# A change to a kernel

A Trainium2 kernel in Tile for eight cores. Each change is traced through the code before it is run; then its result is given, and at the end why.

## The inputs

From the reference program:

~~~python
kernel_name = 'mk_decoder_preln_d1_seqx_r4_79855b'
~~~

The reference program's inputs, by name, type and shape, before any split over the cores:

~~~text
x: bfloat16 [16, 128, 256]
ctx_1024: bfloat16 [16, 128, 256]
L0_attn_Wq: bfloat16 [256, 1024]
L0_attn_Wk: bfloat16 [256, 1024]
L0_attn_Wv: bfloat16 [256, 1024]
L0_attn_Wg: bfloat16 [256, 1024]
L0_attn_Wo: bfloat16 [1024, 256]
L0_xattn_W: bfloat16 [256, 256]
L0_ffn_gate_w: bfloat16 [8, 256]
L0_ffn_down_w: bfloat16 [8, 64, 256]
L0_ffn_down_b: bfloat16 [8, 64]
L0_ffn_up_w: bfloat16 [8, 256, 64]
L0_ffn_up_b: bfloat16 [8, 256]
~~~

## The kernel

This version passes the check below. Lines that stand in the diff are not repeated here, as marked.

~~~python
import numpy as np
from concourse import bass, mybir
F32 = mybir.dt.float32
BF16 = mybir.dt.bfloat16
ACT = mybir.ActivationFunctionType
ALU = mybir.AluOpType
AX = mybir.AxisListType
CORES = ("core_a", "core_b", "hbm")
T = 128
D = 256
# ... lines 11 to 48 stand in the diff
    V, S, P, G, SY = nc.vector, nc.scalar, nc.tensor, nc.gpsimd, nc.sync
    out = outs[0]
    cb_np, cf_np = _consts()
    cb_d = nc.inline_tensor(cb_np, name="cbconst")
    cf_d = nc.inline_tensor(cf_np, name="cfconst")
    import contextlib
    with contextlib.ExitStack() as ctx:
        sb = ctx.enter_context(tc.sbuf_pool(name="sb", bufs=1))
        wk = ctx.enter_context(tc.sbuf_pool(name="wk", bufs=2))
        pp = ctx.enter_context(tc.psum_pool(name="pp", bufs=2))
        pl = ctx.enter_context(tc.psum_pool(name="pl", bufs=2))
        po = ctx.enter_context(tc.psum_pool(name="po", bufs=2))
        def ps(pool, shape, dt=F32, name="t"):
            return pool.tile(shape, dt, name=name, tag="x")
# ... lines 63 to 80 stand in the diff
        SY.dma_start(out=dw[:], in_=ins["L0_ffn_down_w"].rearrange("(i e) c d -> (e c) i d", e=2))
        uw = sb.tile([128, 2, E, 64], BF16, name="uw")
        for c in range(2):
# ... lines 84 to 130 stand in the diff
                P.transpose(pt[:, c, :], src[:, c * 128 : (c + 1) * 128], ident)
            copy(dst, pt[:])
        vcopy = lambda o, i: V.tensor_copy(o, i)
        scopy = lambda o, i: S.copy(o, i)
        wz = sb.tile([128, 512], BF16, name="wz")
        V.memset(wz[:], 0.0)
# ... lines 137 to 164 stand in the diff
                h = hq * 4 + hi
# ... lines 166 to 363 stand in the diff
            for sc in range(2):
                P.matmul(p[:], xn2T[:, sc, :], M[:, sc, b * 128 : b * 128 + 128], start=(sc == 0), stop=(sc == 1))
            nm = wk.tile([128, 1], F32, name="nm", tag="nm")
            V.tensor_reduce(nm[:], p[:], AX.X, ALU.max, negate=True)
            al = wk.tile([128, 128], BF16, name="al", tag="al")
            ssum = wk.tile([128, 1], F32, name="ssum", tag="ssum")
            S.activation(al[:], p[:], ACT.Exp, bias=nm[:], accum_out=ssum[:])
            rsum = wk.tile([128, 1], F32, name="rsum", tag="rsum")
            V.reciprocal(rsum[:], ssum[:])
            pt = ps(pp, [128, 128], BF16, "pta")
            P.transpose(pt[:], al[:], ident)
            alT = wk.tile([128, 128], BF16, name="alT", tag="alT")
            V.tensor_copy(alT[:], pt[:])
            p = ps(pl, [128, D], F32, "pxo")
# ... lines 378 to 391 stand in the diff
            pooled = wk.tile([128, 2], F32, name="pooled", tag="pooled")
            V.tensor_copy(pooled[:], pq[:])
# ... lines 394 to 448 stand in the diff
~~~

## The check

Each version is built for the chip and then run in the instruction-level simulator with its race detector on. The run must end, and the outputs must be finite and agree with the reference within bounds. A version can fail by a data race, a semaphore race, a deadlock, NaN or inf, wrong values, a read of memory that it has not written, or a refusal by the build. The simulator fills memory that was never written with NaN and refuses most reads of bytes that still belong to an earlier tile. Tile gives a tile its slot at its first write; tiles of one tag take their slots in the order in which the code first writes them, while other ready work may be reordered; a deadlock over slots is found when the kernel is built.

## Change 1, to the kernel above

~~~diff
--- before.py
+++ after.py
@@ -11,38 +11,27 @@
 H = 8
 E = 8
 NB = 2
-WARM = 7
+WARM = 12
 LEVELS = [1, 2, 4, 8, 16, 32, 64]
 def input_shard_spec():
     return {"x": (CORES, None, None), "ctx_1024": (CORES, None, None)}
 def _consts():
     ident = np.eye(128, dtype=np.float32)
-    s = np.arange(128)
+    p = np.arange(128)
+    diag = (p[:, None] % 32 == np.arange(32)[None, :]).astype(np.float32)
     masks = []
-    for h in LEVELS[:4]:
-        tcomp = [t for t in range(128) if (t // h) % 2 == 1]
-        m = np.zeros((128, 64), np.float32)
-        for j, t in enumerate(tcomp):
-            lo = (t // h - 1) * h
-            m[lo : lo + h, j] = 1.0
-        masks.append(m)
-    masks = np.concatenate(masks, axis=1)
-    ind = np.zeros((128, 7), np.float32)
-    for j in range(4):
-        ind[32 * j : 32 * j + 16, 3 + j] = 1.0
-    ind[:64, 0] = 1.0
-    ind[0:32, 1] = 1.0
-    ind[64:96, 2] = 1.0
+    for h in LEVELS[:5]:
+        tcomp = np.array([t for t in range(32) if (t // h) % 2 == 1])
+        masks.append(((p[:, None] % 32) // h == tcomp[None, :] // h - 1).astype(np.float32))
     sel = np.zeros((128, 5, 8), np.float32)
-    for p in range(128):
+    for q in range(128):
         for i in range(4):
-            sel[p, i, 2 * i + p // 64] = 1.0
-        if p < 8:
-            sel[p, 4, p] = 1.0
-    iota = np.tile(np.arange(8, dtype=np.float32), (128, 1))
+            sel[q, i, 2 * i + q // 64] = 1.0
+        if q < 8:
+            sel[q, 4, q] = 1.0
     import ml_dtypes
-    cb = np.concatenate([ident, masks], axis=1).astype(ml_dtypes.bfloat16)
-    cf = np.concatenate([ind, sel.reshape(128, 40), iota], axis=1).astype(np.float32)
+    cb = np.concatenate([ident, diag] + masks, axis=1).astype(ml_dtypes.bfloat16)
+    cf = sel.reshape(128, 40).astype(np.float32)
     return cb, cf
 def kernel(tc, ins, outs):
     nc = tc.nc
@@ -63,18 +52,17 @@
         S.preload_act_table(ACT.Sigmoid)
         x_sb = sb.tile([128, NB, D], BF16, name="x_sb")
         SY.dma_start(out=x_sb[:], in_=ins["x"].rearrange("b t d -> t b d"))
-        cb = sb.tile([128, 128 + 256], BF16, name="cb")
+        cb = sb.tile([128, cb_np.shape[1]], BF16, name="cb")
         S.dma_start(out=cb[:], in_=cb_d[:, :])
-        cf = sb.tile([128, 7 + 40 + 8], F32, name="cf")
-        S.dma_start(out=cf[:], in_=cf_d[:, :])
+        cf = sb.tile([128, cf_np.shape[1]], F32, name="cf")
         W = {}
         for n in ("Wg", "Wk", "Wq", "Wv"):
             W[n] = sb.tile([128, 2, H * 128], BF16, name=n)
             SY.dma_start(out=W[n][:], in_=ins["L0_attn_" + n].rearrange("(c p) n -> p c n", p=128))
         ctx_sb = sb.tile([128, NB, D], BF16, name="ctx_sb")
-        S.dma_start(out=ctx_sb[:], in_=ins["ctx_1024"].rearrange("b t d -> t b d"))
+        SY.dma_start(out=ctx_sb[:], in_=ins["ctx_1024"].rearrange("b t d -> t b d"))
         xw_sb = sb.tile([128, 2, D], BF16, name="xw_sb")
-        S.dma_start(out=xw_sb[:], in_=ins["L0_xattn_W"].rearrange("(c p) d -> p c d", p=128))
+        SY.dma_start(out=xw_sb[:], in_=ins["L0_xattn_W"].rearrange("(c p) d -> p c d", p=128))
         Wo = sb.tile([128, H, D], BF16, name="Wo")
         SY.dma_start(out=Wo[:], in_=ins["L0_attn_Wo"].rearrange("(h p) d -> p h d", p=128))
         dw = sb.tile([128, 4, D], BF16, name="dw")
@@ -84,47 +72,22 @@
             SY.dma_start(out=uw[:, c], in_=ins["L0_ffn_up_w"][:, c * 128 : (c + 1) * 128, :].rearrange("e p c -> p e c"))
         gw = sb.tile([8, D], BF16, name="gw")
         SY.dma_start(out=gw[:], in_=ins["L0_ffn_gate_w"][:, :])
+        SY.dma_start(out=cf[:], in_=cf_d[:, :])
         db = sb.tile([128, 4], BF16, name="db")
         SY.dma_start(out=db[:], in_=ins["L0_ffn_down_b"].rearrange("(i e) c -> (e c) i", e=2), allow_slow_non_contiguous=True)
         ub = sb.tile([128, D], BF16, name="ub")
         G.memset(ub[:], 0.0)
         SY.dma_start(out=ub[0:8, :], in_=ins["L0_ffn_up_b"][:, :])
         ident = cb[:, 0:128]
-        mask = lambda i: cb[:, 128 + 64 * i : 192 + 64 * i]
-        sel = cf[:, 7:47].rearrange("p (i e) -> p i e", e=8)
-        iota = cf[:, 47:55]
+        dmask = cb[:, 128:160]
+        mask = lambda i: cb[:, 160 + 16 * i : 176 + 16 * i].bitcast(mybir.dt.uint16)
+        sel = cf[:, 0:40].rearrange("p (i e) -> p i e", e=8)
         ones_b = sb.tile([128, 1], BF16, name="ones_b")
         G.memset(ones_b[:], 1.0)
         mean_f = sb.tile([128, 1], F32, name="mean_f")
         G.memset(mean_f[:], 1.0 / 128)
         mhalf = sb.tile([128, 8], F32, name="mhalf")
         G.memset(mhalf[:], -0.5)
-        econst = sb.tile([128, 8], F32, name="econst")
-        G.memset(econst[:], float(np.e))
-        def layernorm_stats(srcs, mvs):
-            for b, src in enumerate(srcs):
-                st = wk.tile([128, 6], F32, name="st", tag=f"st{b}")
-                V.bn_stats(st[:], src)
-                V.bn_aggr(mvs[:, b, :], st[:])
-        def rstd_of(mvs):
-            ve = wk.tile([128, NB], F32, name="ve2", tag="ve2")
-            V.tensor_scalar(ve[:], mvs[:, :, 1], 1e-5, None, ALU.add)
-            rs = wk.tile([128, NB], F32, name="rs2", tag="rs2")
-            G.tensor_tensor(rs[:], ve[:], mhalf[:, 0:NB], ALU.pow)
-            return rs
-        def layernorm(src, b, out_bf=None, out_f=None):
-            st = wk.tile([128, 6], F32, name="st", tag=f"st{b}")
-            V.bn_stats(st[:], src)
-            mv = wk.tile([128, 2], F32, name="mv", tag=f"mv{b}")
-            V.bn_aggr(mv[:], st[:])
-            ve = wk.tile([128, 1], F32, name="ve", tag=f"ve{b}")
-            V.tensor_scalar(ve[:], mv[:, 1:2], 1e-5, None, ALU.add)
-            rs = wk.tile([128, 1], F32, name="rs", tag=f"rs{b}")
-            G.tensor_tensor(rs[:], ve[:], mhalf[:, 0:1], ALU.pow)
-            if out_bf is not None:
-                V.tensor_scalar(out_bf, src, mv[:, 0:1], rs[:], ALU.subtract, ALU.mult)
-            if out_f is not None:
-                V.tensor_scalar(out_f, src, mv[:, 0:1], rs[:], ALU.subtract, ALU.mult)
         def transpose2(src, dst, copy):
             pt = ps(pp, [128, 2, 128], BF16, "pt")
             for c in range(2):
@@ -137,28 +100,38 @@
         for i in range(WARM):
             p = ps(pp, [128, 512], F32, "pwarm")
             P.matmul(p[:], wz[:, 0:128], wz[:], start=True, stop=True)
+        B = []
+        for b in range(NB):
+            d = {}
+            for n in ("qT", "qP", "kT", "kP", "aB", "sqk", "sqq"):
+                d[n] = sb.tile([128, 2, 128, 4], BF16, name=f"{n}{b}")
+            d["vS"] = sb.tile([128, H, 128], BF16, name=f"vS{b}")
+            d["sml"] = sb.tile([128, H, 32], BF16, name=f"sml{b}")
+            d["sm32"] = sb.tile([128, H, 32], BF16, name=f"sm32_{b}")
+            d["sm64"] = sb.tile([128, H, 64], BF16, name=f"sm64_{b}")
+            G.memset(d["sm64"][64:128], 0.0)
+            d["rq"] = sb.tile([128, H, 128], BF16, name=f"rq{b}")
+            d["oT"] = sb.tile([128, H, 128], BF16, name=f"oT{b}")
+            B.append(d)
+        def rstd(mv, tag, n):
+            ve = wk.tile([128, n], F32, name="ve", tag=f"ve{tag}")
+            V.tensor_scalar(ve[:], mv, 1e-5, None, ALU.add)
+            rs = wk.tile([128, n], F32, name="rs", tag=f"rs{tag}")
+            G.tensor_tensor(rs[:], ve[:], mhalf[:, 0:n], ALU.pow)
+            return rs
         xnT = []
         mvs = wk.tile([128, NB, 2], F32, name="mvs", tag="mvs")
-        layernorm_stats([x_sb[:, b, :] for b in range(NB)], mvs)
-        rs1 = rstd_of(mvs)
+        for b in range(NB):
+            st = wk.tile([128, 6], F32, name="st", tag=f"st{b}")
+            V.bn_stats(st[:], x_sb[:, b, :])
+            V.bn_aggr(mvs[:, b, :], st[:])
+        rs1 = rstd(mvs[:, :, 1], "a", NB)
         for b in range(NB):
             xn = wk.tile([128, D], BF16, name="xn", tag="xn")
             V.tensor_scalar(xn[:], x_sb[:, b, :], mvs[:, b, 0:1], rs1[:, b : b + 1], ALU.subtract, ALU.mult)
             t = sb.tile([128, 2, 128], BF16, name=f"xnT{b}")
             transpose2(xn, t[:], vcopy if b else scopy)
             xnT.append(t)
-        B = []
-        for b in range(NB):
-            d = {}
-            for n in ("qT", "qP", "kT", "kP", "aB", "sqk", "sqq"):
-                d[n] = sb.tile([128, 2, 128, 4], BF16, name=f"{n}{b}")
-            d["aF"] = sb.tile([128, 2, 128, 4], F32, name=f"aF{b}")
-            d["vS"] = sb.tile([128, H, 128], BF16, name=f"vS{b}")
-            d["sm"] = {h: sb.tile([128, H, 64], BF16, name=f"sm{b}_{h}") for h in LEVELS}
-            d["smd"] = sb.tile([128, H, 128], BF16, name=f"smd{b}")
-            d["rq"] = sb.tile([128, H, 128], BF16, name=f"rq{b}")
-            d["oT"] = sb.tile([128, H, 128], BF16, name=f"oT{b}")
-            B.append(d)
         def proj(b, hq, wname, pool, tag):
             p = pool.tile([128, 4, 128], F32, name="pj", tag=tag)
             for hi in range(4):
@@ -166,198 +139,207 @@
                 for c in range(2):
                     P.matmul(p[:, hi, :], W[wname][:, c, h * 128 : (h + 1) * 128], xnT[b][:, c, :], start=(c == 0), stop=(c == 1))
             return p
-        def tree(b, E):
+        def proj_g(b):
+            for hq in range(2):
+                p = proj(b, hq, "Wg", pp, "x")
+                S.activation(B[b]["aB"][:, hq].rearrange("p t i -> p i t"), p[:], ACT.Sigmoid)
+        def proj_k(b):
+            d = B[b]
+            for hq in range(2):
+                p = proj(b, hq, "Wk", po, "x0")
+                S.copy(d["kT"][:, hq].rearrange("p t i -> p i t"), p[:])
+            G.tensor_copy(d["kP"][:, :, 1::2, :], d["kT"][:, :, 1::2, :])
+        def proj_q(b):
+            d = B[b]
+            for hq in range(2):
+                p = proj(b, hq, "Wq", po, "x1")
+                (S.copy if b else V.tensor_copy)(d["qT"][:, hq].rearrange("p t i -> p i t"), p[:])
+        def tree(b):
             d = B[b]
             Tb = {1: d["aB"]}
-            prev = d["aF"]
+            prev = d["aB"]
             n = 128
             for h in (2, 4, 8, 16, 32):
                 n //= 2
-                tf = sb.tile([128, 2, n, 4], F32, name=f"tf{b}_{h}")
+                tb = sb.tile([128, 2, n, 4], BF16, name=f"tb{b}_{h}")
                 pv = prev[:].rearrange("p g (n two) i -> p (g n) two i", two=2)
-                E.tensor_tensor(tf[:].rearrange("p g n i -> p (g n) i"), pv[:, :, 0, :], pv[:, :, 1, :], ALU.mult)
-                tb = sb.tile([128, 2, n, 4], BF16, name=f"tb{b}_{h}")
-                E.tensor_copy(tb[:], tf[:])
+                V.tensor_tensor(tb[:].rearrange("p g n i -> p (g n) i"), pv[:, :, 0, :], pv[:, :, 1, :], ALU.mult)
                 Tb[h] = tb
-                prev = tf
+                prev = tb
             d["Tb"] = Tb
-        for b in range(NB):
-            d = B[b]
-            for hq in range(2):
-                p = proj(b, hq, "Wg", pp, "x")
-                S.activation(d["aF"][:, hq].rearrange("p t i -> p i t"), p[:], ACT.Sigmoid)
-                V.tensor_copy(d["aB"][:, hq], d["aF"][:, hq])
-        for b in range(NB):
-            d = B[b]
-            for hq in range(2):
-                p = proj(b, hq, "Wk", po, "x0")
-                S.copy(d["kT"][:, hq].rearrange("p t i -> p i t"), p[:])
-                S.copy(d["kP"][:, hq, 1::2, :].rearrange("p t i -> p i t"), p[:, :, 1::2])
-        for b in range(NB):
-            d = B[b]
-            for hq in range(2):
-                p = proj(b, hq, "Wq", po, "x1")
-                (S.copy if b else V.tensor_copy)(d["qT"][:, hq].rearrange("p t i -> p i t"), p[:])
-            tree(b, G if b else V)
-        def level_update(b, li):
-            d = B[b]
-            if li == 0:
-                V.tensor_tensor(d["qP"][:], d["qT"][:], d["aB"][:], ALU.mult)
-                return
-            ho = LEVELS[li - 1]
-            nblk = 64 // ho
-            Tv = d["Tb"][ho][:].rearrange("p g (n two) i -> p (g n) two i", two=2)
-            qv = d["qP"][:].rearrange("p g (n two r) i -> p (g n) two r i", two=2, r=ho)
-            kv = d["kP"][:].rearrange("p g (n two r) i -> p (g n) two r i", two=2, r=ho)
-            ks = d["kT"][:].rearrange("p g (n two r) i -> p (g n) two r i", two=2, r=ho) if ho == 1 else kv
-            shp = [128, 2 * nblk, ho, 4]
-            if ho == 32:
-                qv, kv, Tq = qv[:, 1::2], kv[:, 0::2], Tv[:, 1::2]
-                ks = kv
-                Tv = Tv[:, 0::2]
-                shp[1] = 2
-            else:
-                Tq = Tv
-            V.tensor_tensor(kv[:, :, 0], ks[:, :, 0], Tv[:, :, 1].unsqueeze(2).to_broadcast(shp), ALU.mult)
-            V.tensor_tensor(qv[:, :, 1], qv[:, :, 1], Tq[:, :, 0].unsqueeze(2).to_broadcast(shp), ALU.mult)
-        def level_scores(b, li):
-            d = B[b]
-            h = LEVELS[li]
-            p = ps(pl, [128, H, 64], F32, "pa")
-            for hh in range(H):
-                g, i = hh // 4, hh % 4
-                rhs = d["qP"][:, g].rearrange("p (n two r) i -> p n two r i", two=2, r=h)[:, :, 1, :, i]
-                P.matmul(p[:, hh, :], d["kP" if li else "kT"][:, g, :, i], rhs, start=True, stop=True)
-            s = d["sm"][h]
-            if h == 64:
-                S.activation(s[:], p[:], ACT.Copy, scale=cf[:, 0:1])
-            elif h >= 16:
-                o = 1 if h == 32 else 3
-                for j in range(64 // h):
-                    S.activation(s[:, :, h * j : h * j + h], p[:, :, h * j : h * j + h], ACT.Copy, scale=cf[:, o + j : o + 1 + j])
-            else:
-                V.tensor_tensor(s[:], p[:], mask(li).unsqueeze(1).to_broadcast([128, H, 64]), ALU.mult)
-        def level_out(b, li):
-            d = B[b]
-            for n in range(2):
-                if li < 0:
-                    d[f"po{n}"] = po.tile([128, 4, 128], F32, name=f"po{b}{n}", tag=f"x{n}")
-                p = d[f"po{n}"]
-                for hi in range(4):
-                    hh = n * 4 + hi
-                    if li < 0:
-                        P.matmul(p[:, hi, :], d["vS"][:, hh, :], d["smd"][:, hh, :], start=(hi == 0), stop=False, skip_group_check=True)
-                    else:
-                        h = LEVELS[li]
-                        o = p[:, hi, :].rearrange("p (n two r) -> p n two r", two=2, r=h)[:, :, 1, :]
-                        P.matmul(o, d["vS"][:, hh, :], d["sm"][h][:, hh, :].rearrange("p (n r) -> p n r", r=h), start=False, stop=(h == 64), skip_group_check=True)
-        for b in range(NB):
-            d = B[b]
-            level_update(b, 0)
-            for n in range(2):
-                p = ps(pl, [128, 4, 128], F32, "pd")
-                for hi in range(4):
-                    P.matmul(p[:, hi, :], d["kT"][:, n, :, hi], d["qT"][:, n, :, hi], start=True, stop=True)
-                V.tensor_tensor(d["smd"][:, n * 4 : n * 4 + 4, :], p[:], ident.unsqueeze(1).to_broadcast([128, 4, 128]), ALU.mult)
-            G.tensor_tensor(d["sqk"][:], d["kT"][:], d["kT"][:], ALU.mult)
-            level_scores(b, 0)
-        for b in range(NB):
-            d = B[b]
-            G.tensor_tensor(d["sqq"][:], d["qT"][:], d["qT"][:], ALU.mult)
-        for b in range(NB):
-            level_update(b, 1)
-            level_scores(b, 1)
-        for b in range(NB):
-            d = B[b]
-            pn = ps(pp, [128, 2, 8], F32, "pn")
-            for i, sq in enumerate((d["sqk"], d["sqq"])):
-                for h in range(H):
-                    P.matmul(pn[:, i, h : h + 1], sq[:, h // 4, :, h % 4], ones_b[:], start=True, stop=True)
-            nn = wk.tile([128, 2, 8], F32, name="nn", tag="nn")
+        def squares(b, src, dst):
+            d = B[b]
+            G.tensor_tensor(d[dst][:], d[src][:], d[src][:], ALU.mult)
+        def norm(b, key):
+            d = B[b]
+            sq = d["sq" + key]
+            pn = ps(pp, [128, 8], F32, "pn")
+            for h in range(H):
+                P.matmul(pn[:, h : h + 1], sq[:, h // 4, :, h % 4], ones_b[:], start=True, stop=True)
+            nn = wk.tile([128, 8], F32, name="nn", tag="nn")
             V.tensor_scalar(nn[:], pn[:], 1e-24, None, ALU.max)
-            ns = wk.tile([128, 2, 8], F32, name="ns", tag="ns")
+            ns = wk.tile([128, 8], F32, name="ns", tag="ns")
             S.activation(ns[:], nn[:], ACT.Sqrt)
-            rn = wk.tile([128, 2, 8], F32, name="rn", tag="rn")
+            rn = wk.tile([128, 8], F32, name="rn" + key, tag="rn" + key)
             V.reciprocal(rn[:], ns[:])
-            rqb = wk.tile([128, 8], BF16, name="rqb", tag="rqb")
-            V.tensor_copy(rqb[:], rn[:, 1])
-            d["rn"], d["rqb"] = rn, rqb
-        for b in range(NB):
-            level_update(b, 2)
-            level_scores(b, 2)
-        for b in range(NB):
-            d = B[b]
+            return rn
+        def vproj(b):
+            d = B[b]
+            rn = norm(b, "k")
             for n in range(2):
                 p = ps(pp, [128, 4, 128], F32, "pv")
                 for c in range(2):
                     P.matmul(p[:].rearrange("p h d -> p (h d)"), xnT[b][:, c, :], W["Wv"][:, c, n * 512 : (n + 1) * 512], start=(c == 0), stop=(c == 1))
                 for hi in range(4):
-                    S.activation(d["vS"][:, n * 4 + hi, :], p[:, hi, :], ACT.Copy, scale=d["rn"][:, 0, n * 4 + hi : n * 4 + hi + 1])
-        for li in (3, 4, 5, 6):
-            for b in range(NB):
-                level_update(b, li)
-                level_scores(b, li)
-                if li == 3:
-                    level_out(b, -1)
-                    level_out(b, 0)
-                elif li == 4:
-                    level_out(b, 1)
-                    level_out(b, 2)
-                elif li == 5:
-                    d = B[b]
-                    for n in range(2):
-                        p = ps(pp, [128, 4, 128], F32, "pr")
-                        for hi in range(4):
-                            h = n * 4 + hi
-                            P.matmul(p[:, hi, :], d["rqb"][:, h : h + 1].to_broadcast([128, 128]), ident, start=True, stop=True)
-                        S.copy(d["rq"][:, n * 4 : n * 4 + 4, :], p[:])
-                    level_out(b, 3)
-                    level_out(b, 4)
-        x1s = []
-        for b in range(NB):
-            d = B[b]
-            level_out(b, 5)
-            level_out(b, 6)
+                    hh = n * 4 + hi
+                    S.activation(d["vS"][:, hh, :], p[:, hi, :], ACT.Copy, scale=rn[:, hh : hh + 1])
+        def qnorm(b):
+            d = B[b]
+            rn = norm(b, "q")
+            rqb = wk.tile([128, 8], BF16, name="rqb", tag="rqb")
+            V.tensor_copy(rqb[:], rn[:])
             for n in range(2):
-                V.tensor_tensor(d["oT"][:, n * 4 : n * 4 + 4, :], d[f"po{n}"][:], d["rq"][:, n * 4 : n * 4 + 4, :], ALU.mult)
+                p = ps(pp, [128, 4, 128], F32, "pr")
+                for hi in range(4):
+                    h = n * 4 + hi
+                    P.matmul(p[:, hi, :], rqb[:, h : h + 1].to_broadcast([128, 128]), ident, start=True, stop=True)
+                S.copy(d["rq"][:, n * 4 : n * 4 + 4, :], p[:])
+        def level_update(b, li):
+            d = B[b]
+            if li == 0:
+                V.tensor_tensor(d["qP"][:], d["qT"][:], d["aB"][:], ALU.mult)
+                return
+            ho = LEVELS[li - 1]
+            nb = 64 // ho
+            Tv = d["Tb"][ho][:].rearrange("p g (n two) i -> p g n two i", two=2)
+            qv = d["qP"][:].rearrange("p g (n two r) i -> p g n two r i", two=2, r=ho)
+            kv = d["kP"][:].rearrange("p g (n two r) i -> p g n two r i", two=2, r=ho)
+            ks = d["kT"][:].rearrange("p g (n two r) i -> p g n two r i", two=2, r=ho) if ho == 1 else kv
+            k0, k1, q0, q1 = 0, nb, 0, nb
+            if ho == 16:
+                k1, q0 = 3, 1
+            elif ho == 32:
+                k1, q0 = 1, 1
+            def upd(dst, src, tv, lo, hi):
+                if lo == 0 and hi == nb:
+                    f = lambda a: a.rearrange("p g n r i -> p (g n) r i")
+                    V.tensor_tensor(f(dst), f(src), tv.rearrange("p g n i -> p (g n) i").unsqueeze(2).to_broadcast([128, 2 * nb, ho, 4]), ALU.mult)
+                elif hi - lo == 1:
+                    V.tensor_tensor(dst[:, :, lo], src[:, :, lo], tv[:, :, lo].unsqueeze(2).to_broadcast([128, 2, ho, 4]), ALU.mult)
+                else:
+                    for g in range(2):
+                        V.tensor_tensor(dst[:, g, lo:hi], src[:, g, lo:hi], tv[:, g, lo:hi].unsqueeze(2).to_broadcast([128, hi - lo, ho, 4]), ALU.mult)
+            upd(kv[:, :, :, 0], ks[:, :, :, 0], Tv[:, :, :, 1], k0, k1)
+            upd(qv[:, :, :, 1], qv[:, :, :, 1], Tv[:, :, :, 0], q0, q1)
+        def diag(b):
+            d = B[b]
+            p = ps(pl, [128, H, 32], F32, "pd")
+            for hh in range(H):
+                for j in range(4):
+                    P.matmul(p[32 * j : 32 * j + 32, hh, :], d["kT"][:, hh // 4, 32 * j : 32 * j + 32, hh % 4], d["qT"][:, hh // 4, 32 * j : 32 * j + 32, hh % 4], start=True, stop=True, skip_group_check=True)
+            V.tensor_tensor(d["sml"][:], p[:], dmask.unsqueeze(1).to_broadcast([128, H, 32]), ALU.mult)
+        def level_scores(b, li):
+            d = B[b]
+            h = LEVELS[li]
+            kk = d["kP" if li else "kT"]
+            if h <= 16:
+                p = ps(pl, [128, H, 16], F32, "pa")
+                nq = 16 // h
+                for hh in range(H):
+                    g, i = hh // 4, hh % 4
+                    qv = d["qP"][:, g].rearrange("p (n two r) i -> p n two r i", two=2, r=h)
+                    for j in range(4):
+                        P.matmul(p[32 * j : 32 * j + 32, hh, :], kk[:, g, 32 * j : 32 * j + 32, i], qv[:, nq * j : nq * j + nq, 1, :, i], start=True, stop=True, skip_group_check=True)
+                o = d["sml"][:].rearrange("p hh (n two r) -> p hh n two r", two=2, r=h)[:, :, :, 1, :]
+                m = mask(li).rearrange("p (n r) -> p n r", r=h).unsqueeze(1).to_broadcast([128, H, nq, h])
+                V.copy_predicated(o, m, p[:].rearrange("p hh (n r) -> p hh n r", r=h))
+            elif h == 32:
+                p = ps(pl, [128, H, 32], F32, "pb")
+                for hh in range(H):
+                    g, i = hh // 4, hh % 4
+                    for j in (0, 2):
+                        P.matmul(p[32 * j : 32 * j + 32, hh, :], kk[:, g, 32 * j : 32 * j + 32, i], d["qP"][:, g, 32 * j + 32 : 32 * j + 64, i], start=True, stop=True, skip_group_check=True)
+                for j in (0, 2):
+                    S.copy(d["sm32"][32 * j : 32 * j + 32], p[32 * j : 32 * j + 32])
+            else:
+                p = ps(pl, [64, H, 64], F32, "pc")
+                for hh in range(H):
+                    g, i = hh // 4, hh % 4
+                    P.matmul(p[:, hh, :], kk[:, g, 0:64, i], d["qP"][:, g, 64:128, i], start=True, stop=True, skip_group_check=True)
+                S.copy(d["sm64"][0:64], p[:])
+        def out_local(b):
+            d = B[b]
+            for n in range(2):
+                d[f"po{n}"] = po.tile([128, H, 64], F32, name=f"po{b}{n}", tag=f"x{n}")
+            for j in (0, 2, 1, 3):
+                o = d[f"po{j // 2}"]
+                c = 32 * (j % 2)
+                for hh in range(H):
+                    P.matmul(o[:, hh, c : c + 32], d["vS"][32 * j : 32 * j + 32, hh, :], d["sml"][32 * j : 32 * j + 32, hh, :], start=(j % 2 == 0 and hh == 0), stop=False, skip_group_check=True)
+        def out_32(b):
+            d = B[b]
+            for j in (0, 2):
+                o = d[f"po{j // 2}"]
+                for hh in range(H):
+                    P.matmul(o[:, hh, 32:64], d["vS"][32 * j : 32 * j + 32, hh, :], d["sm32"][32 * j : 32 * j + 32, hh, :], start=False, stop=(j == 0), skip_group_check=True)
+        def out_64(b):
+            d = B[b]
+            for hh in range(H):
+                P.matmul(d["po1"][:, hh, :], d["vS"][:, hh, :], d["sm64"][:, hh, :], start=False, stop=True, skip_group_check=True)
+        x1s = [None] * NB
+        def finish_attn(b):
+            d = B[b]
+            for n in range(2):
+                V.tensor_tensor(d["oT"][:, :, n * 64 : n * 64 + 64], d[f"po{n}"][:], d["rq"][:, :, n * 64 : n * 64 + 64], ALU.mult)
             pw = ps(pl, [128, D], F32, "pw")
             for h in range(H):
                 P.matmul(pw[:], d["oT"][:, h, :], Wo[:, h, :], start=(h == 0), stop=(h == H - 1))
             x1 = sb.tile([128, D], F32, name=f"x1_{b}")
             V.tensor_tensor(x1[:], pw[:], x_sb[:, b, :], ALU.add)
-            x1s.append(x1)
+            x1s[b] = x1
         def tr4(srcs, dst, copy):
             pt = ps(pp, [128, 4, 128], BF16, "ptw")
             for i, s in enumerate(srcs):
                 P.transpose(pt[:, i, :], s, ident)
             copy(dst, pt[:, 0 : len(srcs), :])
         xwT = sb.tile([128, 2, 2, 128], BF16, name="xwT")
-        tr4([xw_sb[:, sc, dc * 128 : dc * 128 + 128] for dc in range(2) for sc in range(2)], xwT[:].rearrange("p a b s -> p (a b) s"), scopy)
         ctxT = sb.tile([128, 2, NB, 128], BF16, name="ctxT")
-        tr4([ctx_sb[:, b, dc * 128 : dc * 128 + 128] for dc in range(2) for b in range(NB)], ctxT[:].rearrange("p a b s -> p (a b) s"), scopy)
         dwT = sb.tile([128, 2, 4, 128], BF16, name="dwT")
-        for dc in range(2):
-            tr4([dw[:, i, dc * 128 : dc * 128 + 128] for i in range(4)], dwT[:, dc], scopy)
         uwT = sb.tile([128, 4, D], BF16, name="uwT")
-        for dc in range(2):
-            tr4([uw[:, dc].rearrange("p e c -> p (e c)")[:, i * 128 : i * 128 + 128] for i in range(4)], uwT[:, :, dc * 128 : dc * 128 + 128], scopy)
         gwT = sb.tile([128, 2, 8], F32, name="gwT")
-        pt = ps(pp, [128, 2, 8], BF16, "ptg")
-        for dc in range(2):
-            P.transpose(pt[:, dc, :], gw[:, dc * 128 : dc * 128 + 128], cb[0:8, 0:8])
-        V.tensor_copy(gwT[:], pt[:])
         M = sb.tile([128, 2, NB * 128], BF16, name="M")
-        for sc in range(2):
-            p = ps(pp, [128, NB * 128], F32, "pM")
+        def prep_x():
+            tr4([xw_sb[:, sc, dc * 128 : dc * 128 + 128] for dc in range(2) for sc in range(2)], xwT[:].rearrange("p a b s -> p (a b) s"), scopy)
+            tr4([ctx_sb[:, b, dc * 128 : dc * 128 + 128] for dc in range(2) for b in range(NB)], ctxT[:].rearrange("p a b s -> p (a b) s"), scopy)
+            for sc in range(2):
+                p = ps(pp, [128, NB * 128], F32, "pM")
+                for dc in range(2):
+                    P.matmul(p[:], xwT[:, dc, sc, :], ctxT[:, dc].rearrange("p b t -> p (b t)"), start=(dc == 0), stop=(dc == 1))
+                S.copy(M[:, sc, :], p[:])
+        def prep_f():
             for dc in range(2):
-                P.matmul(p[:], xwT[:, dc, sc, :], ctxT[:, dc].rearrange("p b t -> p (b t)"), start=(dc == 0), stop=(dc == 1))
-            S.copy(M[:, sc, :], p[:])
+                tr4([dw[:, i, dc * 128 : dc * 128 + 128] for i in range(4)], dwT[:, dc], scopy)
+            for dc in range(2):
+                tr4([uw[:, dc].rearrange("p e c -> p (e c)")[:, i * 128 : i * 128 + 128] for i in range(4)], uwT[:, :, dc * 128 : dc * 128 + 128], scopy)
+            pt = ps(pp, [128, 2, 8], BF16, "ptg")
+            for dc in range(2):
+                P.transpose(pt[:, dc, :], gw[:, dc * 128 : dc * 128 + 128], cb[0:8, 0:8])
+            S.copy(gwT[:], pt[:])
         mine = sb.tile([128, NB, D], BF16, name="mine")
-        every = sb.tile([128, 8, NB, D], BF16, name="every")
-        x2s = []
-        for b in range(NB):
+        every = sb.tile([128, NB, 8, D], BF16, name="every")
+        x2s = [None] * NB
+        def layernorm(src, b, out_bf, out_f=None):
+            st = wk.tile([128, 6], F32, name="st", tag=f"st{b}")
+            V.bn_stats(st[:], src)
+            mv = wk.tile([128, 2], F32, name="mv", tag=f"mv{b}")
+            V.bn_aggr(mv[:], st[:])
+            rs = rstd(mv[:, 1:2], b, 1)
+            V.tensor_scalar(out_bf, src, mv[:, 0:1], rs[:], ALU.subtract, ALU.mult)
+            if out_f is not None:
+                V.tensor_scalar(out_f, src, mv[:, 0:1], rs[:], ALU.subtract, ALU.mult)
+        def xattn(b):
             xn2 = wk.tile([128, D], BF16, name="xn2", tag="xn2")
-            layernorm(x1s[b][:], b, out_bf=xn2[:])
+            layernorm(x1s[b][:], b, xn2[:])
             xn2T = wk.tile([128, 2, 128], BF16, name="xn2T", tag="xn2T")
             transpose2(xn2, xn2T[:], vcopy)
             p = ps(pl, [128, 128], F32, "psc")
@@ -378,14 +360,12 @@
             P.matmul(p[:], alT[:], ctx_sb[:, b, :], start=True, stop=True)
             x2 = sb.tile([128, D], F32, name=f"x2_{b}")
             V.scalar_tensor_tensor(x2[:], p[:], rsum[:], x1s[b][:], ALU.mult, ALU.add)
-            x2s.append(x2)
-        for b in range(NB):
+            x2s[b] = x2
+        def experts(b):
             x2 = x2s[b]
             xn3 = wk.tile([128, D], BF16, name="xn3", tag="xn3")
             xn3f = wk.tile([128, D], F32, name="xn3f", tag="xn3f")
-            layernorm(x2[:], b, out_bf=xn3[:], out_f=xn3f[:])
-            xn3T = wk.tile([128, 2, 128], BF16, name="xn3T", tag="xn3T")
-            transpose2(xn3, xn3T[:], vcopy)
+            layernorm(x2[:], b, xn3[:], xn3f[:])
             pq = ps(pp, [128, 2], F32, "ppool")
             for dc in range(2):
                 P.matmul(pq[:, dc : dc + 1], xn3f[:, dc * 128 : dc * 128 + 128], mean_f[:], start=True, stop=True)
@@ -394,55 +374,105 @@
             pg = ps(pp, [128, 8], F32, "pgate")
             for dc in range(2):
                 P.matmul(pg[:], pooled[:, dc : dc + 1].to_broadcast([128, 128]), gwT[:, dc, :], start=(dc == 0), stop=(dc == 1))
-            nmx = wk.tile([128, 1], F32, name="nmx", tag="nmx")
-            V.tensor_reduce(nmx[:], pg[:], AX.X, ALU.max, negate=True)
-            gl = wk.tile([128, 8], F32, name="gl", tag="gl")
-            V.tensor_scalar(gl[:], pg[:], nmx[:], None, ALU.add)
-            ge = wk.tile([128, 8], F32, name="ge", tag="ge")
-            G.tensor_tensor(ge[:], econst[:], gl[:], ALU.pow)
-            gs = wk.tile([128, 1], F32, name="gs", tag="gs")
-            V.tensor_reduce(gs[:], ge[:], AX.X, ALU.add)
-            gr = wk.tile([128, 1], F32, name="gr", tag="gr")
-            V.reciprocal(gr[:], gs[:])
-            gg = wk.tile([128, 8], F32, name="gg", tag="gg")
-            V.tensor_scalar(gg[:], ge[:], gr[:], None, ALU.mult)
-            m8 = wk.tile([128, 8], F32, name="m8", tag="m8")
-            V.max(m8[:], gg[:])
-            V.memset(m8[:, 2:8], -1.0)
-            left = wk.tile([128, 8], F32, name="left", tag="left")
-            V.match_replace(left[:], m8[:], gg[:], 0.0)
-            top = wk.tile([128, 8], F32, name="top", tag="top")
-            tsum = wk.tile([128, 1], F32, name="tsum", tag="tsum")
-            V.scalar_tensor_tensor(top[:], gg[:], 0.0, left[:], ALU.add, ALU.subtract, accum_out=tsum[:])
-            te = wk.tile([128, 1], F32, name="te", tag="te")
-            V.tensor_scalar(te[:], tsum[:], 1e-8, None, ALU.add)
-            tr = wk.tile([128, 1], F32, name="tr", tag="tr")
-            V.reciprocal(tr[:], te[:])
-            wsl = wk.tile([128, 5, 8], F32, name="wsl", tag="wsl")
-            V.scalar_tensor_tensor(wsl[:], top[:].unsqueeze(1).to_broadcast([128, 5, 8]), tr[:], sel, ALU.mult, ALU.mult)
-            wp = wk.tile([128, 5], F32, name="wp", tag="wp")
-            V.tensor_reduce(wp[:], wsl[:], AX.X, ALU.add)
-            wpb = wk.tile([128, 1], BF16, name="wpb", tag="wpb")
-            V.tensor_copy(wpb[:], wp[:, 4:5])
+            xn3T = wk.tile([128, 2, 128], BF16, name="xn3T", tag="xn3T")
+            transpose2(xn3, xn3T[:], vcopy)
             ph = ps(pl, [128, 4, 128], F32, "ph")
             for i in range(4):
                 for dc in range(2):
                     P.matmul(ph[:, i, :], dwT[:, dc, i, :], xn3T[:, dc, :], start=(dc == 0), stop=(dc == 1))
+            lg = wk.tile([128, 16], F32, name="lg", tag="lg")
+            V.memset(lg[:, 8:16], -3.0e38)
+            V.tensor_copy(lg[:, 0:8], pg[:])
+            m8 = wk.tile([128, 8], F32, name="m8", tag="m8")
+            V.max(m8[:], lg[:, 0:8])
+            nh = wk.tile([128, 1], F32, name="nh", tag="nh")
+            V.tensor_scalar(nh[:], m8[:, 0:1], -0.5, None, ALU.mult)
+            tu = wk.tile([128, 8], F32, name="tu", tag="tu")
+            S.activation(tu[:], lg[:, 0:8], ACT.Tanh, bias=nh[:], scale=0.5)
+            V.memset(m8[:, 2:8], -3.0e38)
+            left = wk.tile([128, 16], F32, name="left", tag="left")
+            V.match_replace(left[:], m8[:], lg[:], -3.2e38)
+            chosen = wk.tile([128, 8], F32, name="chosen", tag="chosen")
+            V.tensor_scalar(chosen[:], left[:, 0:8], -3.1e38, None, ALU.is_lt)
             hg = wk.tile([128, 4, 128], BF16, name="hg", tag="hg")
             for i in range(4):
                 S.activation(hg[:, i, :], ph[:, i, :], ACT.Gelu, bias=db[:, i : i + 1])
+            den = wk.tile([128, 8], F32, name="den", tag="den")
+            V.tensor_scalar(den[:], tu[:], -1.0, 1.0, ALU.mult, ALU.add)
+            rden = wk.tile([128, 8], F32, name="rden", tag="rden")
+            V.reciprocal(rden[:], den[:])
+            eall = wk.tile([128, 8], F32, name="eall", tag="eall")
+            esum = wk.tile([128, 1], F32, name="esum", tag="esum")
+            V.scalar_tensor_tensor(eall[:], tu[:], 1.0, rden[:], ALU.add, ALU.mult, accum_out=esum[:])
+            etop = wk.tile([128, 8], F32, name="etop", tag="etop")
+            tsum = wk.tile([128, 1], F32, name="tsum", tag="tsum")
+            V.scalar_tensor_tensor(etop[:], eall[:], 0.0, chosen[:], ALU.add, ALU.mult, accum_out=tsum[:])
+            wsl = wk.tile([128, 5, 8], F32, name="wsl", tag="wsl")
+            V.tensor_tensor(wsl[:], etop[:].unsqueeze(1).to_broadcast([128, 5, 8]), sel, ALU.mult)
+            te = wk.tile([128, 1], F32, name="te", tag="te")
+            V.scalar_tensor_tensor(te[:], esum[:], 1e-8, tsum[:], ALU.mult, ALU.add)
+            wp = wk.tile([128, 5], F32, name="wp", tag="wp")
+            V.tensor_reduce(wp[:], wsl[:], AX.X, ALU.add)
+            tr = wk.tile([128, 1], F32, name="tr", tag="tr")
+            V.reciprocal(tr[:], te[:])
             hw = wk.tile([128, 4, 128], BF16, name="hw", tag="hw")
             for i in range(4):
                 V.tensor_scalar(hw[:, i, :], hg[:, i, :], wp[:, i : i + 1], None, ALU.mult)
+            wpb = wk.tile([128, 1], BF16, name="wpb", tag="wpb")
+            V.tensor_copy(wpb[:], wp[:, 4:5])
             pf = ps(pl, [128, D], F32, "pf")
-            P.matmul(pf[:], wpb[:].to_broadcast([128, 128]), ub[:], start=True, stop=False)
             for i in range(4):
-                P.matmul(pf[:], hw[:, i, :], uwT[:, i, :], start=False, stop=(i == 3))
-            V.tensor_tensor(mine[:, b, :], pf[:], x2[:], ALU.add)
-        with tc.collective(replica_groups=[list(range(8))], shared_outs=[every[:]], sems=1) as cc:
-            (recv,) = cc.sems
-            cc.remote_dma_broadcast_einops(
-                every[:].rearrange("p r b d -> p r (b d)"), mine[:].rearrange("p b d -> p (b d)"), remote_sem=recv, repeat="R p f -> S p R f"
-            )
-            cc.wait_inc(recv, 16, acquire=[every[:]])
-        SY.dma_start(out=out.rearrange("(r b) t d -> t r b d", b=NB), in_=every[:])
+                P.matmul(pf[:], hw[:, i, :], uwT[:, i, :], start=(i == 0), stop=False)
+            P.matmul(pf[:], wpb[:].to_broadcast([128, 128]), ub[:], start=False, stop=True)
+            V.scalar_tensor_tensor(mine[:, b, :], pf[:], tr[:], x2[:], ALU.mult, ALU.add)
+        proj_g(0)
+        proj_g(1)
+        proj_k(0)
+        tree(0)
+        proj_q(0)
+        proj_k(1)
+        tree(1)
+        proj_q(1)
+        for b in range(NB):
+            squares(b, "kT", "sqk")
+        for b in range(NB):
+            squares(b, "qT", "sqq")
+        for b in range(NB):
+            level_update(b, 0)
+            diag(b)
+            level_scores(b, 0)
+        for li in (1, 2):
+            for b in range(NB):
+                level_update(b, li)
+                level_scores(b, li)
+        for b in range(NB):
+            vproj(b)
+        for li in (3, 4):
+            for b in range(NB):
+                level_update(b, li)
+                level_scores(b, li)
+        for b in range(NB):
+            level_update(b, 5)
+            level_scores(b, 5)
+            out_local(b)
+            qnorm(b)
+        prep_x()
+        for b in range(NB):
+            level_update(b, 6)
+            level_scores(b, 6)
+            out_32(b)
+            out_64(b)
+        for b in range(NB):
+            finish_attn(b)
+        xattn(0)
+        prep_f()
+        xattn(1)
+        experts(0)
+        experts(1)
+        with tc.collective(replica_groups=[list(range(8))], shared_outs=[every[:]], sems=NB) as cc:
+            for b in range(NB):
+                cc.remote_dma_broadcast_einops(every[:, b], mine[:, b, :], remote_sem=cc.sems[b], repeat="R p f -> S p R f")
+            for b in range(NB):
+                cc.wait_inc(cc.sems[b], 16, acquire=[every[:, b]])
+        for b in range(NB):
+            SY.dma_start(out=out.rearrange("(r b) t d -> b t r d", b=NB)[b], in_=every[:, b])
~~~

### Trace

1. Hunks, in diff order.
 - Constants: `WARM` is 12. `cb` becomes ident, `diag` and five 16-column masks. `cf` becomes `sel` only.
 - Loads: `cf`, `ctx_sb` and `xw_sb` move to the SY queue. `econst`, `iota` and the old layernorm helpers go.
 - Buffers: `aF`, `sm` and `smd` go; `sml`, `sm32` and `sm64` come.
 - Projections and tree: `kP` odd columns are copied by G, and the tree is bf16.
 - Attention: 32-token blocks, `copy_predicated`, and `po{n}` as `[128, H, 64]` split by token half.
 - Tail: the gate uses Tanh, normalisation moves after `pf`, `every` becomes `[128, NB, 8, D]`, and there are two broadcasts on two semaphores.

2. Constant widths: 128 + 32 + 5·16 = 240. `dmask` is 128:160 and mask 4 is 224:240, so all are inside. `cf` is 40 wide and `sel` reads 0:40. `cf` is loaded before its only reader, `wsl`. No printed line uses `iota`, `econst` or `ind` any more.

3. PSUM space: `pp` has 2 banks, `pl` has 2, and `po` has tags x0 and x1 at 2 each, 8 in all. `po{n}` is 8·64·4 = 2048 bytes, one bank; `pc` is the same size. SBUF shrinks, since `aF`, the `tf` tiles, seven `sm` and `smd` go.

4. Is `kP` complete before level 1? G writes `kP[:, :, 1::2, :]`. `level_update(b, 1)` has ho = 1, nb = 64, and writes the even tokens from `kT`. Level 0 reads `kT`. Complete.

5. Update shapes.
 - ho = 1: the n step is 8 elements and 64·8 = 512, the g step, so `(g n)` merges.
 - ho = 8: `Tb[8]` has n = 16, giving 8 pairs, and nb = 8. It agrees.
 - ho = 16: nb = 4; keys take 0:3 and queries 1:4, per g, as `[128, 3, 16, 4]`. Level 5 needs key blocks 0 and 2 and query blocks 1 and 3. Level 6 needs keys 0:64 and queries 64:128. Key block 3 and query block 0 are never used again.
 - ho = 32: keys block 0, queries block 1, as `[128, 2, 32, 4]`. Correct.

6. Score tiles. `diag` writes `p[32 * j : 32 * j + 32, hh, :]` for j = 0..3, so every byte that `dmask` multiplies is written. Outputs start at 0, 32, 64 and 96, the column tile positions that the Trainium skill's TensorE page allows. Every matmul is a lone start/stop group, so cleared bits lose no partial sum. Different column tiles may write one bank at once, by the PSUM page.

7. Levels 0 to 4: nq = 16/h, so for h = 1, j = 3 the slice is 48:64 of 64, and for h = 16, j = 3 it is 3:4 of 4. All 16 columns of each `hh` are written. The mask holds where `(p % 32) // h == tcomp // h - 1`, the matching left sibling. `copy_predicated` fills only those entries of `sml`, which `diag` left zero; levels are disjoint. The mask is 0x3F80 or 0 as uint16. Operands are SBUF bf16 out, SBUF mask and one PSUM fp32 input, all from partition 0: one PSUM tensor input, which is permitted. The Trainium skill does not say whether the mask's width must match the data, so a little risk of refusal stays.

8. `sm32`: copies fill partitions 0:32 and 64:96, and `out_32` reads exactly j = 0 and 2. `sm64`: G zeroes 64:128 and S fills 0:64; `out_64` reads all 128. No unwritten read. In `pb`, S reads only the quadrants that matmuls wrote.

9. Accumulation in `po`. `start=(j % 2 == 0 and hh == 0)` fires once per bank, on j = 0 for `po0` and j = 2 for `po1`, with 128 output partitions, so all quadrants clear. Later writes to fresh columns overwrite. `out_32` adds to columns 32:64: tokens 32:64 in `po0`, 96:128 in `po1`. `out_64` adds to all of `po1`. Values are right, and each bank gets a stop.

10. Can row tiles collide? `out_local` contracts over 32 partitions, so j = 0 is row tile 0 and j = 1 row tile 32, both into `po0`; j = 2 and 3 share `po1`. The language rule warns that queue order is not enough across row tiles. The order is `(0, 2, 1, 3)`: eight j = 2 matmuls into the other bank stand between the last j = 0 write and the first j = 1 write. Those eight share one row group, with a floor near 25 ns between starts (TensorE page), so about 200 ns separate the two starts. A 32-column matmul's stream and drain at 2.4 GHz is about 160 cycles, near 70 ns, and at 1.2 GHz about 135 ns. MATMULs also start and end in program order. Overlap on `po0` is therefore not expected, and the same spacing holds for j = 2 to j = 3. No semaphore separates them, so a checker that demands one would object.

11. Later accumulations: `out_32` j = 0 and j = 2 go to different banks. The following `out_64` uses all 128 rows, so it shares rows with row tile 64 and is not a disjoint row tile. `qnorm` matmuls come between `out_local` and `out_32` as written.

12. Norms: `rnk` scales V by token partition, and the transposed broadcast of `rqb` gives `rq` by token column. `finish_attn` multiplies halves 0:64 and 64:128, so `oT` is complete. The bf16 tree rounds its products of sigmoids at each of its five levels, which is likely small beside bf16 scores.

13. Slots: `out_local(0)` and `(1)` take the two slots of x0 and x1 after the projections were copied out; nothing else asks for `po`. In `experts`, `pt` takes the slot of `pq`, freed by `pooled`, and `pf` needs a `pl` slot that older readers free. `m8` columns 2:8 are overwritten after `V.max`, and column 0 is kept for `nh`. No cycle.

14. Gate: with x = l − max, tu = tanh(x/2) ≤ 0, so `den` is in [1, 2] and `(1 + tu)/(1 − tu)` = exp(x). The six −3.0e38 entries match padding `lg[:, 8:16]`, so only the top two logits turn to −3.2e38, which is finite and below −3.1e38. `te` = tsum + 1e-8·esum equals the old normaliser times `esum`. Multiplying `pf` by `tr` covers the bias too. No NaN or change of meaning.

15. Collective: each semaphore receives one broadcast and is waited for 16, as the single one was. Sources `mine[:, b, :]` and destinations `every[:, b]` are disjoint by b, and the output view `b t r d` matches `[t, 8, D]`. Increments of one cannot satisfy the other.

16. Forecast: coverage, shapes, slots and algebra close. The riskiest access is the shared `po` bank across row tiles; it closes by the spacing from `for j in (0, 2, 1, 3):`, though by time rather than by a wait. A data race there is the leading alternative, and a refusal of the predicated copy comes second. A pass is the likelier result.

Verdict before the run: it passes the check (chance of passing: 66 in 100).

### Result

The version failed with a data race.

~~~text
concourse.bass_interp.WorkerRaceCondition: Worker process crashed during simulation: 1 (exit code 1), 2 (exit code 1), 3 (exit code 1), 4 (exit code 1), 5 (exit code 1), 6 (exit code 1), 7 (exit code 1), 8 (exit code 1)
Worker 1 raised bass_rust.PsumBankConflict: PSUM bank conflict (core 0): PE WRITE(po00_888) and the earlier PE WRITE(po00_888) both use PSUM bank 4, partitions 0-31, and nothing orders them: the earlier instruction is PE instruction #1104 and engine PE is only synchronized with PE instructions through #976. PSUM collision: two Tensor Engine matmuls from different row tiles (stationary operands at SBUF partitions 0 and 32, tiling mode 32x128) write the same PSUM bank quadrant (partitions 0-127 and 0-127) without ordering. The PE array runs different row tiles of one tiling mode concurrently; on [cut]
Prior Instruction I-897 :  PE Matmult out=[dt.float32@po00_888_set+448:[[512, 128], [1, 32]]] in=[dt.bfloat16@sml0_182_set+224:[[256, 32], [1, 32]], dt.bfloat16@vS0_181_set+896:[[1024, 32], [1, 128]]] start_tensor_calc=False stop_tensor_calc=False tile_size=(32, 128) tile_position=(0, 0) ldweights=False  layer=timed_kernel
Current Instruction I-906 :  PE Matmult out=[dt.float32@po00_888_set+32:[[512, 128], [1, 32]]] in=[dt.bfloat16@sml0_182_set+8192:[[256, 32], [1, 32]], dt.bfloat16@vS0_181_set+32768:[[1024, 32], [1, 128]]] start_tensor_calc=False stop_tensor_calc=False tile_size=(32, 128) tile_position=(32, 0) ldweights=False  layer=timed_kernel
Prior Instruction Traceback:
File "kernel.py", line 457, in kernel
out_local(b)
File "kernel.py", line 278, in out_local
P.matmul(o[:, hh, c : c + 32], d["vS"][32 * j : 32 * j + 32, hh, :], d["sml"][32 * j : 32 * j + 32, hh, :], start=(j % 2 == 0 and hh == 0), stop=False, skip_group_check=True)
~~~

## Trying a fix

Step 10 found it: `out_local` writes `po00` (bank 4) from j = 0 at partition 0 and j = 1 at partition 32, spaced by time only; PE #1104 is synchronized through #976. One 128-row contraction over zero-padded scores cures both halves and absorbs `out_32`.

~~~diff
--- before.py
+++ after.py
@@ -108,5 +108,6 @@
             d["vS"] = sb.tile([128, H, 128], BF16, name=f"vS{b}")
             d["sml"] = sb.tile([128, H, 32], BF16, name=f"sml{b}")
-            d["sm32"] = sb.tile([128, H, 32], BF16, name=f"sm32_{b}")
+            d["sm32"] = sb.tile([128, H, 128], BF16, name=f"sm32_{b}")
+            G.memset(d["sm32"][:], 0.0)
             d["sm64"] = sb.tile([128, H, 64], BF16, name=f"sm64_{b}")
             G.memset(d["sm64"][64:128], 0.0)
@@ -261,5 +262,5 @@
                         P.matmul(p[32 * j : 32 * j + 32, hh, :], kk[:, g, 32 * j : 32 * j + 32, i], d["qP"][:, g, 32 * j + 32 : 32 * j + 64, i], start=True, stop=True, skip_group_check=True)
                 for j in (0, 2):
-                    S.copy(d["sm32"][32 * j : 32 * j + 32], p[32 * j : 32 * j + 32])
+                    S.copy(d["sm32"][32 * j : 32 * j + 32, :, 32 * j + 32 : 32 * j + 64], p[32 * j : 32 * j + 32])
             else:
                 p = ps(pl, [64, H, 64], F32, "pc")
@@ -272,15 +273,9 @@
             for n in range(2):
                 d[f"po{n}"] = po.tile([128, H, 64], F32, name=f"po{b}{n}", tag=f"x{n}")
-            for j in (0, 2, 1, 3):
-                o = d[f"po{j // 2}"]
-                c = 32 * (j % 2)
+            for j in range(4):
+                V.tensor_copy(d["sm32"][32 * j : 32 * j + 32, :, 32 * j : 32 * j + 32], d["sml"][32 * j : 32 * j + 32])
+            for n in range(2):
                 for hh in range(H):
-                    P.matmul(o[:, hh, c : c + 32], d["vS"][32 * j : 32 * j + 32, hh, :], d["sml"][32 * j : 32 * j + 32, hh, :], start=(j % 2 == 0 and hh == 0), stop=False, skip_group_check=True)
-        def out_32(b):
-            d = B[b]
-            for j in (0, 2):
-                o = d[f"po{j // 2}"]
-                for hh in range(H):
-                    P.matmul(o[:, hh, 32:64], d["vS"][32 * j : 32 * j + 32, hh, :], d["sm32"][32 * j : 32 * j + 32, hh, :], start=False, stop=(j == 0), skip_group_check=True)
+                    P.matmul(d[f"po{n}"][:, hh, :], d["vS"][:, hh, :], d["sm32"][:, hh, 64 * n : 64 * n + 64], start=(hh == 0), stop=(n == 0), skip_group_check=True)
         def out_64(b):
             d = B[b]
@@ -461,5 +456,4 @@
             level_update(b, 6)
             level_scores(b, 6)
-            out_32(b)
             out_64(b)
         for b in range(NB):
~~~

Every write to `po0` and `po1` now contracts over all 128 partitions, so no bank sees two row tiles. The four local blocks and two level-5 blocks are disjoint, and the memset covers the rest. `sm32` grows by 1536 bytes per partition for each b, less than the removed tiles freed. The predicated copy, the Tanh gate and the two broadcasts remain unproven by the stopped run. Chance of passing: 83 in 100.

The patched version passed the check.

The run passed, so the patched lines meet the check; they were not run on a chip. The patch cures the fault: `po0` and `po1` now receive only 128-row contractions. It gives up the 32-partition contractions and `out_32`, but keeps the block-wise scores and `out_64`. The cause misassigns a number: the message calls the "earlier instruction" #1104, and it is the engine that is "only synchronized with PE instructions through #976".

## Why change 1 failed

The Trainium skill's PSUM page decides it: different row tiles may not write one bank at the same time, and software must order them. Disjoint columns do not help. Before the change, `level_out` contracted all 128 partitions of `smd` and `sm`, so each bank saw one row tile.

On a chip the pair is a real hazard: the PSUM page measured error 1004 at four or more columns, and these write 32. Whether the eight intervening j = 2 matmuls would always separate them in time is not run, so harm on this schedule is not settled.

The trace in hindsight. Step 10 found the exact place and then closed it wrongly: "Overlap on `po0` is therefore not expected, and the same spacing holds for j = 2 to j = 3." It replaced the ordering the rule demands with a time estimate, although it wrote "No semaphore separates them". The estimate rests on a measured issue floor, which is not an ordering. Starting and ending in program order does not by itself keep two matmuls of different row tiles from overlapping. The same step had already quoted the rule that queue order is not enough across row tiles.

Step 11 met another row-tile change on `po0`, `out_32` j = 0 after `out_local` j = 1, and the like on `po1`, j = 2 after j = 3, only with the remark that `qnorm` matmuls come between. Lying between is not an ordering by itself. In the written order the `pr` matmuls do wait for `rqb`, which is made from `pn` matmuls that follow `out_local`, so these pairs may be ordered; the first run stopped before testing them. The patched version has none of these pairs.

To carry over. When a change slices a matmul's contraction into blocks of 32 or 64 partitions, list every row tile that writes each PSUM bank and quadrant; two different ones of one tiling mode need a real ordering, separate PSUM tiles or a single row tile instead, and neither issue order nor estimated spacing supplies the ordering.
